# A change to a kernel

A Trainium2 kernel in raw Bass. Each change is traced through the code before it is run; then its result is given, and at the end why.

## The inputs

From the reference program:

~~~python
kernel_name = 'mk_conv_preact_d2_conv_nchw512_r4_bf2af3'
~~~

The reference program's inputs, by name, type and shape:

~~~text
x: float32 [8, 128, 16, 16]
L0_conv_sin: float32 [256, 16]
L0_conv_cos: float32 [256, 16]
L0_conv_w_qkvo: float32 [512, 128]
L0_conv_b_qkvo: float32 [512]
L0_conv_w_lepe: float32 [128, 1, 5, 5]
L0_conv_b_lepe: float32 [128]
L0_conv_w_proj: float32 [128, 128]
L0_conv_b_proj: float32 [128]
L1_conv_norm_w: float32 [128]
L1_conv_norm_b: float32 [128]
L1_conv_W_in: float32 [128, 32]
L1_conv_conv_w: float32 [64, 1, 4]
L1_conv_conv_b: float32 [64]
L1_conv_W_x: float32 [34, 64]
L1_conv_W_dt: float32 [64, 2]
L1_conv_b_dt: float32 [64]
L1_conv_A_log: float32 [64, 16]
L1_conv_D: float32 [64]
L1_conv_W_out: float32 [32, 64]
L1_conv_proj_w: float32 [128, 128]
L1_conv_proj_b: float32 [128]
L1_conv_skip_scale: float32 [1]
~~~

## The kernel

This version passes the check below. Parts that the changes do not touch are left out, as marked.

~~~python
from contextlib import ExitStack
import concourse.bass as bass
from concourse import mybir
F32 = mybir.dt.float32
BF16 = mybir.dt.bfloat16
ALU = mybir.AluOpType
ACT = mybir.ActivationFunctionType
AX_X = mybir.AxisListType.X
P = 128
B, C, H, W = 8, 128, 16, 16
T = H * W
HEADS, HD = 8, 16
Q, CM = 4, 32
DI, DS, DCONV, DTR = 64, 16, 4, 2
GROUPS, DD = 8, 8
KS, PAD = 5, 2
WP = W + 2 * PAD
PATCH = ((0, 0), (0, 1), (0, 3), (1, 3))
PLACES = ((0, 0), (0, 1), (1, -1), (1, 1), (2, 0), (3, -1), (3, 1), (4, 0))
ROUNDS = len(PLACES)
SHIFTS = [y * WP + x for y, x in PATCH]
GN_EPS = LN_EPS = 1e-5
LOADS = 4
# ... lines 24 to 34 left out
CC, CC_COLS = columns([("group", P), ("eps", 1), ("ident", P), ("head", P), ("headq", P), ("rot", P), ("groupsum", P),
                       ("center", P), ("mean", P), ("half", P), ("zeps", 1), ("pick", 4 * P), ("place", P),
                       ("ident32", CM)])
def block_kernel(nc, x, w0, w1, cc, out):
    with ExitStack() as ctx:
        def sb(name, shape, dt=F32):
            return ctx.enter_context(nc.sbuf_tensor(name, shape, dt))
        sems = {}
        def S(name):
            if name not in sems:
                sems[name] = ctx.enter_context(nc.semaphore(name))
            return sems[name]
        X = sb("X", [P, B, T])
        W0s, W1s, CCs = sb("W0s", [P, W0_COLS]), sb("W1s", [P, W1_COLS]), sb("CCs", [P, CC_COLS])
        gst, gmv, gin = sb("gst", [P, B, 6]), sb("gmv", [P, B, 2]), sb("gin", [P, B, 2])
        gavg, gnv, gln, grs, gsq = (sb(n, [P, B, w]) for n, w in
                                    (("gavg", 2), ("gnv", 1), ("gln", 1), ("grs", 1), ("gsq", 1)))
        wpatch = sb("wpatch", [P, Q * ROUNDS, CM])
        wtap = sb("wtap", [P, DI])
        wdt = sb("wdt", [P, P])
# ... lines 55 to 58 left out
        xg0, e_qk, r_qk = sb("xg0", [P, T]), sb("e_qk", [P, 2, T]), sb("r_qk", [P, 2, T])
# ... lines 60 to 66 left out
        QKR = [sb(f"QKR_{j}", [P, 2, T]) for j in range(2)]
        lz, zS = sb("lz", [P, T]), [sb(f"zS_{j}", [P, T]) for j in range(2)]
        KVT, KVM = sb("KVT", [P, 4, P]), [sb(f"KVM_{j}", [P, P]) for j in range(2)]
        u1, u2, u3 = sb("u1", [P, T]), sb("u2", [P, T]), sb("u3", [P, T])
        x1sq, gi, ga, nv, lnv, rs = (sb(n, [P, w]) for n, w in (
            ("x1sq", T), ("gi", 2), ("ga", 2), ("nv", 1), ("lnv", 1), ("rs", 1)))
        xg, sq, lr, rr, xl = (sb(n, [P, T]) for n in ("xg", "sq", "lr", "rr", "xl"))
        XN = [sb(f"XN_{j}", [P, DCONV - 1 + T]) for j in range(2)]
        XN4 = sb("XN4", [P, Q, T])
        xk = [sb(f"xk_{j}", [P, T]) for j in range(2)]
        xs = [sb(f"xs_{j}", [P, 2, T]) for j in range(2)]
        zs = [sb(f"zs_{j}", [P, 2, T]) for j in range(2)]
        ab, rl, lnu, um1, cor, dl1 = (sb(n, [P, 2 * T]) for n in ("ab", "rl", "lnu", "um1", "cor", "dl1"))
        delta = sb("delta", [P, 2 * T])
        du = [sb(f"du_{j}", [P, 2 * T]) for j in range(2)]
        dlt = [sb(f"dlt_{k}", [P, 4, T]) for k in range(LOADS)]
# ... lines 83 to 89 left out
        F0, F1, F2, Y = (ctx.enter_context(nc.psum_tensor(n, [P, 512], F32)) for n in ("F0", "F1", "F2", "Y"))
        DU = ctx.enter_context(nc.psum_tensor("DU", [P, 2, 2, 2 * T], F32))
        def flat(ap):
            return ap.rearrange("p a t -> p (a t)")
        def wt(name, i=0, n=None, rows=P):
            for tile, table in ((W0s, W0), (W1s, W1), (CCs, CC)):
                if name in table:
                    a, w = table[name]
                    n = w if n is None else n
                    return tile[0:rows, a + i:a + i + n]
        def wait(eng, name, count):
            if not isinstance(count, int) or count > 0:
                eng.wait_ge(S(name), count)
# ... lines 103 to 109 left out
        def periods(eng, chains, start, unit, finish):
            weights, front, mid, tail, back = chains
            def run(works, last):
                for s in range(last):
                    segment(works, s)
            def period(b, j, ahead=3, behind=True):
                works = []
                if behind:
                    works.append(begin(back, b - 1, 1 - j))
                if ahead > 0:
                    works.append(begin(tail, b + 1, 1 - j))
                if ahead > 1:
                    works.append(begin(mid, b + 2, j))
                if ahead > 2:
                    works.append(begin(front, b + 3, 1 - j))
                for g in range(GROUPS):
                    seg = iter(range(SIDES * g, SIDES * (g + 1)))
                    unit(b, j, g, lambda: segment(works, next(seg)), ahead > 0)
            f, m, t, w = PROLOGUE
            run([begin(tail, 0, 0, t[0]), begin(mid, 0, 0, m[0]), begin(mid, 1, 1, m[1]), begin(front, 0, 0, f[0]),
                 begin(front, 1, 1, f[1]), begin(front, 2, 0, f[2]), begin(weights, 0, 0, w[0])], 5 * SEGMENTS)
            start()
            period(0, 0, behind=False)
            with eng.Fori(0, (B - 4) // 2) as pair:
                period(2 * pair + 1, 1)
                period(2 * pair + 2, 0)
            for left in (2, 1, 0):
                period(B - 1 - left, (B - 1 - left) % 2, ahead=left)
            finish()
            run([begin(back, B - 1, 1)], SEGMENTS)
        SIDES = 4
        SEGMENTS = SIDES * GROUPS
        IDLE = 100 * SEGMENTS
        PROLOGUE = ((18, 48, 88), (48, 88), (90,), (29,))
        LAG = 1
        LEAD = 2
        v_dram = nc.dram_tensor("v_scratch", [P, WP * WP + SHIFTS[-1]], F32).ap()
        xn_dram = nc.dram_tensor("xn_scratch", [P, DCONV - 1 + T], F32).ap()
        delta_dram = nc.dram_tensor("delta_scratch", [2, DI, 2, 2 * T], F32).ap()
        bc_dram = nc.dram_tensor("bc_scratch", [2, DS, 2 * 2 * T], F32).ap()
# ... lines 150 to 153 left out
        def _(sp):
            sp.dma_start(X[:, 0:1, :], x_dram[:, 0:1, :]).then_inc(S("x0_loaded"), 16)
            cc_first = CC["ident"][0]
            sp.dma_start(CCs[:, 0:cc_first], cc[:, 0:cc_first]).then_inc(S("group_loaded"), 16)
            cc_split = CC["pick"][0]
            sp.dma_start(CCs[:, cc_first:cc_split], cc[:, cc_first:cc_split]).then_inc(S("cc_loaded"), 16)
            sp.dma_start(X[:, 1:, :], x_dram[:, 1:, :]).then_inc(S("x_loaded"), 16)
            sp.dma_start(CCs[:, cc_split:], cc[:, cc_split:]).then_inc(S("w1_loaded"), 16)
            sp.dma_start(W1s[:], w1).then_inc(S("w1_loaded"), 16)
            def front(b, j):
                yield 11
                sp.wait_ge(S("vpad_ready"), b + 1)
                sp.dma_start(v_dram, vpad[:]).then_inc(S("v_out"), 16)
                yield 20
                sp.wait_ge(S("v_out"), 16 * (b + 1))
                for n, off in enumerate(SHIFTS):
                    sp.dma_start(V4[CM * n:CM * n + CM, :, :],
                                 v_dram[:, off:off + WP * WP].rearrange("(q c) n -> c q n", q=Q)).then_inc(
                                     S("v_shifted"), 16)
            def mid(b, j):
                yield 24
                sp.wait_ge(S("xn_ready"), b + 1)
                sp.dma_start(xn_dram, XN[j][:]).then_inc(S("xn_out"), 16)
                yield 24
                sp.wait_ge(S("xn_out"), 16 * (b + 1))
                for k in range(DCONV):
                    sp.dma_start(XN4[CM * k:CM * k + CM, :, :],
                                 xn_dram[:, k:k + T].rearrange("(q c) t -> c q t", q=Q)).then_inc(S("xn_shifted"), 16)
            def spill(b, j):
                sp.wait_ge(S("delta_ready"), b + 1)
                wait(sp, "decay_ready", GROUPS * (b - 1))
                for half in range(2):
                    sp.dma_start(delta_dram[j, :, half, :], delta[DI * half:DI * half + DI, :]).then_inc(
                        S("delta_out"), 16)
            def tail(b, j):
                first = isinstance(b, int) and b == 0
                yield 9
                sp.wait_ge(S("bc_ready"), b + 1)
                sp.dma_start(bc_dram.rearrange("w s (h n) -> h (w s) n", h=2), bc[:]).then_inc(S("bc_out"), 16)
                if first:
                    yield 9
                    spill(b, j)
                yield 11
                sp.wait_ge(S("bc_out"), 16 * (b + 1))
                for which, copies in enumerate((Bs[j], Cs[j])):
                    sp.dma_start(flat(copies[:]), bc_dram[which].unsqueeze(1).broadcast_to(
                        [DS, DD, 2 * 2 * T])).then_inc(S("bc_copied"), 16)
                if not first:
                    yield 14
                    spill(b, j)
            def back(b, j):
                yield 31
                sp.wait_ge(S("f2_read"), b + 2)
                sp.dma_start(out_dram[:, bass.ds(b, 1), :], X[:, bass.ds(b, 1), :]).then_inc(S("stored"), 16)
            def load_delta(b, j, g):
                if g == 0:
                    sp.wait_ge(S("delta_out"), 16 * 2 * (b + 1))
                wait(sp, "decay_ready", GROUPS * b + g - LOADS + 1)
                rows = delta_dram[j, DD * g:DD * g + DD].rearrange("d h n -> d (h n)")
                sp.dma_start(flat(dlt[g % LOADS][:]), rows.unsqueeze(0).broadcast_to([DS, DD, 4 * T])).then_inc(
                    S(f"delta_copied_{g % LOADS}"), 16)
            def start():
                for g in range(LOADS):
                    load_delta(0, 0, g)
            def unit(b, j, g, side, more):
                side()
                side()
                if g + LOADS < GROUPS:
                    load_delta(b, j, g + LOADS)
                elif more:
                    load_delta(b + 1, 1 - j, g + LOADS - GROUPS)
                side()
                side()
            def weights(b, j):
                yield from ()
            periods(sp, (weights, front, mid, tail, back), start, unit, lambda: None)
            sp.wait_ge(S("stored"), 16 * B)
        @block.tensor
        def _(pe):
            mm = nc.tensor.matmul
            def setup():
                pe.wait_ge(S("group_loaded"), 16)
                averages(0, 0, 1, F0)
                pe.wait_ge(S("cc_loaded"), 16)
                pe.wait_ge(S("wqkvo_loaded"), 16)
            def averages(k, lo, hi, bank):
                pe.wait_ge(S("gin_ready"), k + 1)
                mm(bank[:, 0:2 * (hi - lo)], wt("group"), gin[:, lo:hi, :].rearrange("p b s -> p (b s)"),
                   start=True, stop=True).then_inc(S("gavg_done"), 1)
            def weights(b, j):
                yield 3
                averages(1, 1, B, F2)
                yield 9
                pe.wait_ge(S("gavg_ready"), 2)
                pe.wait_ge(S("w0_loaded"), 16)
                pe.wait_ge(S("w1_loaded"), 32)
                mm(F2[:, 0:P], wt("wdt_in", rows=DTR), wt("wdt_out", rows=DTR), start=True, stop=True)
                mm(F2[:, P:P + 1], wt("pw"), wt("lnb"), start=True, stop=True)
                for kg in range(2):
                    last = mm(F2[:, T + P * kg:T + P * kg + P], wt("wout", P * kg, P), wt("center"),
                              start=True, stop=True)
                last.then_inc(S("wprod_done"), 1)
# ... lines 256 to 292 left out
            def mid(b, j):
                for n, (dy, dx) in enumerate(PLACES):
                    yield (0, 0, 4, 5, 6, 6, 7, 7)[n]
                    if n == 0:
                        pe.wait_ge(S("weights_ready"), 1)
                        pe.wait_ge(S("v_shifted"), 16 * len(SHIFTS) * (b + 1))
                        wait(pe, "xl_ready", b)
                    at = dy * WP + dx
                    for q in range(Q):
                        img = V4[:, q, at:at + H * WP].rearrange("p (h w) -> p h w", h=H)
                        last = mm(F1[CM * q:CM * q + CM, 0:T], wpatch[:, ROUNDS * q + n, :],
                                  img[:, :, 0:W],
                                  start=(n == 0), stop=(n == ROUNDS - 1))
                last.then_inc(S("lepe_done"), 1)
                yield 8
                pe.wait_ge(S("kvm_ready"), b + 1)
                pe.wait_ge(S("rope_ready"), b + 1)
                mm(F1[:, T:2 * T], KVM[j][:], QKR[j][:, 0, :], start=True, stop=True).then_inc(S("res_done"), 1)
                yield 12
                pe.wait_ge(S("u3_ready"), b + 1)
                mm(F1[:, 0:T], wt("wproj"), u3[:], start=True, stop=True).then_inc(S("proj_done"), 1)
                yield 15
                pe.wait_ge(S("gi_ready"), b + 1)
                mm(F1[:, T:T + 2], wt("groupsum"), gi[:], start=True, stop=True).then_inc(S("g2_done"), 1)
                yield 19
                pe.wait_ge(S("xg_ready"), b + 1)
                mm(F1[:, 0:T], wt("center"), xg[:], start=True, stop=True).then_inc(S("xc_done"), 1)
                yield 20
                pe.wait_ge(S("sq_ready"), b + 1)
                mm(F1[:, T:2 * T], wt("mean"), sq[:], start=True, stop=True).then_inc(S("var_done"), 1)
            def quarters(half):
                return XN4[:].rearrange("p (a h) t -> p a h t", h=2)[:, :, half, :]
            def tail(b, j):
                yield 4
                pe.wait_ge(S("xn_shifted"), 16 * DCONV * (b + 1))
                wait(pe, "bc_ready", b)
                wait(pe, "f2_read", max(1, b - 1) if isinstance(b, int) else b - 1)
                for half in range(2):
                    last = mm(F2[DI * half:DI * half + DI, :], wtap[:], quarters(half), start=True, stop=True)
                last.then_inc(S("xp_done"), 1)
                yield 5
                pe.wait_ge(S("xs_ready"), b + 1)
                for kg in range(2):
                    for i in range(Q):
                        half, qq = divmod(i, 2)
                        last = mm(F2[CM * i:CM * i + CM, T * kg:T * kg + T], wt("wz", CM * kg, CM),
                                  XN4[:, 2 * qq + half, :], start=True, stop=True)
                last.then_inc(S("z_done"), 1)
                yield 6
                pe.wait_ge(S("zs_ready"), b + 1)
                mm(F2[:], wdt[:], flat(xs[j][:]), start=True, stop=True).then_inc(S("dt_done"), 1)
                yield 8
                pe.wait_ge(S("lnu_ready"), b + 1)
                pe.wait_ge(S("cor_ready"), b + 1)
                mm(F2[0:2 * 2 * DS, :], wt("wBC"), flat(xs[j][:]), start=True, stop=True).then_inc(S("bc_done"), 1)
            def back(b, j):
                yield 16
                pe.wait_ge(S("y2_ready"), b + 1)
                pe.wait_ge(S("xk_ready"), b + 1)
                pe.wait_ge(S("f2_read"), b + 1)
                pe.wait_ge(S("bc_ready"), min(b + 3, B) if isinstance(b, int) else b + 3)
                for kg in range(2):
                    mm(F2[:, 0:T], cwout[:, kg, :], y2[:, kg, :], start=(kg == 0), stop=False)
                mm(F2[:, 0:T], wt("center"), xk[j][:], start=False, stop=True).then_inc(S("xc2_done"), 1)
                yield 24
                pe.wait_ge(S("sq2_ready"), b + 1)
                mm(F2[:, T:2 * T], wt("mean"), sq2[:], start=True, stop=True).then_inc(S("var2_done"), 1)
                yield 28
                pe.wait_ge(S("xl2_ready"), b + 1)
                mm(F2[:, 0:T], wt("pw"), xl2[:], start=True, stop=True).then_inc(S("proj2_done"), 1)
# ... lines 363 to 384 left out
            def start():
                pe.wait_ge(S("du_ready"), 1)
                broadcast_du(0, 0, 0)
# ... lines 388 to 408 left out
        def _(act):
# ... lines 410 to 413 left out
            def setup():
                nc.scalar.preload_act_table_set("natural_log_exp_and_others")
                act.wait_ge(S("group_loaded"), 16)
                deviations(0, 0, 1)
                act.wait_ge(S("cc_loaded"), 16)
                act.wait_ge(S("wqkvo_loaded"), 16)
                act.wait_ge(S("vpad_zero"), 1)
                act.wait_ge(S("borders_zero"), 6)
            def deviations(k, lo, hi):
                act.wait_ge(S("gnv_ready"), k + 1)
                af(gln[:, lo:hi, :], gnv[:, lo:hi, :], ACT.Ln, bias=wt("eps"), scale=-1.0).then_inc(S("gln_ready"), 1)
                act.wait_ge(S("gln_ready"), k + 1)
                af(grs[:, lo:hi, :], gln[:, lo:hi, :], ACT.Exp, scale=-0.5).then_inc(S("grs_ready"), 1)
            def front(b, j):
                yield 2
                act.wait_ge(S("qk_done"), b + 1)
                for i in range(2):
                    bias, src = wt("bqkvo", i, 1), F0[:, T * i:T * i + T]
                    af(e_qk[:, i, :], src, ACT.Exp, bias=bias)
                    af(r_qk[:, i, :], src, ACT.Relu, bias=bias).then_inc(S("qk_act"), 1)
                yield 8
                act.wait_ge(S("q_ready"), b + 1)
                af(Mq[:], wt("headq"), ACT.Copy, scale=qsum[:]).then_inc(S("mq_ready"), 1)
                yield 10
                act.wait_ge(S("vo_done"), b + 1)
                wait(act, "lepe_done", b)
                af(vpad[:, 0:WP * WP].rearrange("p (h w) -> p h w", h=WP)[:, PAD:PAD + H, PAD:PAD + W],
                   F0[:, 0:T].rearrange("p (h w) -> p h w", h=H),
                   ACT.Identity, bias=wt("bqkvo", 2, 1)).then_inc(S("vpad_ready"), 1)
                yield 10
                af(vS[:], F0[:, 0:T], ACT.Identity, bias=wt("bqkvo", 2, 1))
                yield 10
                wait(act, "u3_ready", b - 1)
                af(oS[j][:], F0[:, T:2 * T], ACT.Identity, bias=wt("bqkvo", 3, 1)).then_inc(S("o_ready"), 1)
                yield 14
                act.wait_ge(S("nmx_ready"), b + 1)
                af(Ex[:], F0[:, 0:T], ACT.Exp, bias=nmx[:], accum_out=sumE[:]).then_inc(S("exp_eff"), 1)
                yield 17
                act.wait_ge(S("kk_ready"), b + 1)
                af(Mk[:], wt("head"), ACT.Copy, scale=ksum[:]).then_inc(S("mk_ready"), 1)
                yield 20
                act.wait_ge(S("den_done"), b + 1)
                wait(act, "u1_ready", b - 1)
                af(lz[:], F0[:, 0:T], ACT.Ln, bias=wt("zeps")).then_inc(S("lz_ready"), 1)
                yield 28
                act.wait_ge(S("lz_ready"), b + 1)
                af(zS[j][:], lz[:], ACT.Exp, scale=-1.0).then_inc(S("zS_ready"), 1)
                yield 28
                act.wait_ge(S("kvT_done"), b + 1)
                nc.scalar.copy(flat(KVT[:]), F0[:]).then_inc(S("kvT_ready"), 1)
            def mid(b, j):
                yield 13
                act.wait_ge(S("x1_ready"), b + 1)
                af(x1sq[:].unsqueeze(1), X[:, bass.ds(b, 1), :], ACT.Square, accum_out=gi[:, 1:2]).then_inc(
                    S("gi_ready"), 1)
                yield 16
                act.wait_ge(S("nv_ready"), b + 1)
                af(lnv[:], nv[:], ACT.Ln, bias=wt("eps"), scale=-1.0).then_inc(S("lnv_ready"), 1)
                yield 16
                act.wait_ge(S("lnv_ready"), b + 1)
                af(rs[:], lnv[:], ACT.Exp, scale=-0.5).then_inc(S("rs_ready"), 1)
                yield 18
                act.wait_ge(S("xc_done"), b + 1)
                af(sq[:], F1[:, 0:T], ACT.Square).then_inc(S("sq_ready"), 1)
                yield 20
                act.wait_ge(S("var_done"), b + 1)
                af(lr[:], F1[:, T:2 * T], ACT.Ln, bias=wt("eps")).then_inc(S("lr_ready"), 1)
                yield 20
                act.wait_ge(S("lr_ready"), b + 1)
                af(rr[:], lr[:], ACT.Exp, scale=-0.5).then_inc(S("rr_ready"), 1)
                yield 23
                act.wait_ge(S("xl_ready"), b + 1)
                wait(act, "z_done", b)
                wait(act, "xk_ready", b - 1)
                af(XN[j][:, DCONV - 1:], xl[:], ACT.Identity, bias=wt("lnb")).then_inc(S("xn_ready"), 1)
            def tail(b, j):
                yield 4
                act.wait_ge(S("xp_done"), b + 1)
                wait(act, "y_summed", GROUPS * (b - 1))
                af(flat(xs[j][:]), F2[:], ACT.Silu, bias=wt("convb")).then_inc(S("xs_ready"), 1)
                act.wait_ge(S("z_done"), b + 1)
                wait(act, "y2_ready", b - 1)
                af(flat(zs[j][:]), F2[:], ACT.Silu).then_inc(S("zs_ready"), 1)
                nc.scalar.preload_act_table_set("natural_log_exp_and_others")
                yield 4
                act.wait_ge(S("dt_done"), b + 1)
                wait(act, "delta_ready", b)
                af(rl[:], F2[:], ACT.Relu, bias=wt("bdt"))
                af(ab[:], F2[:], ACT.Abs, bias=wt("bdt")).then_inc(S("abs_ready"), 1)
                yield 4
                act.wait_ge(S("abs_ready"), b + 1)
                af(F2[:], ab[:], ACT.Exp, scale=-1.0).then_inc(S("em_ready"), 1)
                yield 5
                act.wait_ge(S("em_ready"), b + 1)
                wait(act, "cor_ready", b)
                af(um1[:], F2[:], ACT.Identity, bias=1.0)
                yield 5
                wait(act, "dl1_ready", b)
                af(lnu[:], F2[:], ACT.Ln, bias=1.0).then_inc(S("lnu_ready"), 1)
                yield 8
                act.wait_ge(S("bc_done"), b + 1)
                wait(act, "bc_copied", 16 * 2 * b)
                wait(act, "hc_ready", GROUPS * (b - 1))
                nc.scalar.copy(bc[:], F2[0:2 * 2 * DS, :]).then_inc(S("bc_ready"), 1)
                yield 16
                wait(act, "xc2_done", b - 1)
                af(xk[j][:], XN[j][:, DCONV - 1:], ACT.Copy, scale=wt("skip")).then_inc(S("xk_ready"), 1)
            def back(b, j):
                yield 23
                act.wait_ge(S("xc2_done"), b + 1)
                af(sq2[:], F2[:, 0:T], ACT.Square).then_inc(S("sq2_ready"), 1)
                yield 25
                act.wait_ge(S("var2_done"), b + 1)
                af(lr2[:], F2[:, T:2 * T], ACT.Ln, bias=wt("eps")).then_inc(S("lr2_ready"), 1)
                yield 25
                act.wait_ge(S("lr2_ready"), b + 1)
                af(rr2[:], lr2[:], ACT.Exp, scale=-0.5).then_inc(S("rr2_ready"), 1)
            def decay(b, g):
                wait(act, "h_ready", GROUPS * b + g - 3)
                act.wait_ge(S(f"delta_copied_{g % LOADS}"), 16 * (GROUPS // LOADS * b + g // LOADS + 1))
                af(dec[g % 4][:, :, 1:T], dlt[g % LOADS][:, :, 1:T], ACT.Exp, scale=negA[:, g:g + 1]).then_inc(
                    S("decay_ready"), 1)
            def start():
                act.wait_ge(S("negA_ready"), 1)
                for g in range(LEAD):
                    decay(0, g)
            def unit(b, j, g, side, more):
                side()
                side()
                if g + LEAD < GROUPS:
                    decay(b, g + LEAD)
                elif more:
                    decay(b + 1, g + LEAD - GROUPS)
                side()
                side()
            def weights(b, j):
                yield 10
                deviations(1, 1, B)
                yield 23
                act.wait_ge(S("w0_loaded"), 16)
                act.wait_ge(S("w1_loaded"), 32)
                af(negA0[:], wt("alog"), ACT.Exp).then_inc(S("expA"), 1)
# ... lines 556 to 558 left out
        def _(pool):
            tt = nc.gpsimd.tensor_tensor
            nc.gpsimd.memset(vpad[:], 0.0).then_inc(S("vpad_zero"), 1)
            for j in range(2):
                nc.gpsimd.memset(XN[j][:, 0:DCONV - 1], 0.0).then_inc(S("borders_zero"), 1)
            for tile in dec:
                nc.gpsimd.memset(tile[:, :, 0:1], 0.0).then_inc(S("borders_zero"), 1)
            pool.wait_ge(S("w0_loaded"), 16)
            def front(b, j):
                yield 20
                pool.wait_ge(S("kk_ready"), b + 1)
                tt(t1[:], QK[:], wt("cos").unsqueeze(1).broadcast_to([P, 2, T]), ALU.mult).then_inc(S("t1_ready"), 1)
                yield 22
                pool.wait_ge(S("t1_ready"), b + 1)
                pool.wait_ge(S("t2_ready"), b + 1)
                wait(pool, "res_done", b - 1)
                tt(QKR[j][:], t1[:], t2[:], ALU.add).then_inc(S("rope_ready"), 1)
            def mid(b, j):
                yield 10
                pool.wait_ge(S("u2_ready"), b + 1)
                pool.wait_ge(S("o_ready"), b + 1)
                tt(u3[:], u2[:], oS[j][:], ALU.mult).then_inc(S("u3_ready"), 1)
            def tail(b, j):
                yield 8
                pool.wait_ge(S("cor_ready"), b + 1)
                pool.wait_ge(S("lnu_ready"), b + 1)
                tt(dl1[:], lnu[:], cor[:], ALU.subtract).then_inc(S("dl1_ready"), 1)
                yield 12
                pool.wait_ge(S("dl1_ready"), b + 1)
                wait(pool, "delta_out", 16 * 2 * b)
                tt(delta[:], dl1[:], rl[:], ALU.add).then_inc(S("delta_ready"), 1)
                pool.wait_ge(S("delta_ready"), b + 1)
                wait(pool, "du_bc", GROUPS * (b - 1))
                tt(du[j][:], delta[:], flat(xs[j][:]), ALU.mult).then_inc(S("du_ready"), 1)
            def back(b, j):
                yield from ()
            def unit(b, j, g, side, more):
                side()
                side()
                u = GROUPS * b + g
                pool.wait_ge(S("h_ready"), u + 1)
                if g == 0:
                    pool.wait_ge(S("bc_copied"), 16 * 2 * (b + 1))
                tt(hst[g % 4][:], hst[g % 4][:], flat(Cs[j][:]), ALU.mult).then_inc(S("hc_ready"), 1)
                side()
                side()
            def weights(b, j):
                yield from ()
            periods(pool, (weights, front, mid, tail, back), lambda: None, unit, lambda: None)
        @block.vector
        def _(dve):
            v = nc.vector
            def setup():
                statistics(0, 0, 1, F0)
                dve.wait_ge(S("cc_loaded"), 16)
                dve.wait_ge(S("borders_zero"), 6)
            def statistics(k, lo, hi, bank):
                for b in range(lo, hi):
                    dve.wait_ge(S(("x0_loaded", "x_loaded")[k]), 16)
                    v.bn_stats(gst[:, b, :], X[:, b, :]).then_inc(S("gst_ready"), 1)
                for b in range(lo, hi):
                    dve.wait_ge(S("gst_ready"), b + 1)
                    v.bn_aggr(gmv[:, b, :], gst[:, b, :]).then_inc(S("gmv_ready"), 1)
                dve.wait_ge(S("gmv_ready"), hi)
                means = gmv[:, lo:hi, 0:1]
                v.tensor_tensor(gsq[:, lo:hi, :], means, means, ALU.mult).then_inc(S("gsq_ready"), 1)
                v.tensor_copy(gin[:, lo:hi, 0:1], means)
                dve.wait_ge(S("gsq_ready"), 2 * k + 1)
                v.tensor_tensor(gin[:, lo:hi, 1:2], gsq[:, lo:hi, :], gmv[:, lo:hi, 1:2], ALU.add).then_inc(
                    S("gin_ready"), 1)
                dve.wait_ge(S("gavg_done"), k + 1)
                v.tensor_copy(gavg[:, lo:hi, :].rearrange("p b s -> p (b s)"), bank[:, 0:2 * (hi - lo)]).then_inc(
                    S("gavg_ready"), 1)
                dve.wait_ge(S("gavg_ready"), k + 1)
                averages = gavg[:, lo:hi, 0:1]
                v.tensor_tensor(gsq[:, lo:hi, :], averages, averages, ALU.mult).then_inc(S("gsq_ready"), 1)
                dve.wait_ge(S("gsq_ready"), 2 * k + 2)
                v.tensor_tensor(gnv[:, lo:hi, :], gsq[:, lo:hi, :], gavg[:, lo:hi, 1:2], ALU.subtract).then_inc(
                    S("gnv_ready"), 1)
            def weights(b, j):
                yield 0
                statistics(1, 1, B, F2)
                yield 8
                dve.wait_ge(S("w0_loaded"), 16)
                dve.wait_ge(S("w1_loaded"), 32)
                v.tensor_tensor(wpatch[:], wt("ident32").unsqueeze(1).broadcast_to([P, Q * ROUNDS, CM]),
                                wt("wlepe").unsqueeze(2).broadcast_to([P, Q * ROUNDS, CM]), ALU.mult)
                yield 11
                v.tensor_tensor(wtap[:], wt("wxp"), wt("convw"), ALU.mult)
                v.tensor_scalar(dsel[:].rearrange("p a m -> p (a m)"), wt("ident"), wt("D"), None, ALU.mult).then_inc(
                    S("weights_ready"), 1)
                yield 24
                dve.wait_ge(S("wprod_done"), 1)
                v.tensor_tensor(wdt[:], F2[:, 0:P], wt("half"), ALU.mult)
                v.tensor_copy(flat(cwout[:]), F2[:, T:2 * T])
                v.tensor_tensor(bout[:], F2[:, P:P + 1], wt("pb"), ALU.add).then_inc(S("f2_read"), 1)
                yield 24
                dve.wait_ge(S("expA"), 1)
                v.tensor_scalar(negA[:], negA0[:], -1.0, None, ALU.mult).then_inc(S("negA_ready"), 1)
            def front(b, j):
                yield 1
                dve.wait_ge(S("grs_ready"), 1 if isinstance(b, int) and b == 0 else 2)
                wait(dve, "vo_done", b)
                v.tensor_scalar(xg0[:].unsqueeze(1), X[:, bass.ds(b, 1), :], gavg[:, bass.ds(b, 1), 0:1],
                                grs[:, bass.ds(b, 1), :], ALU.subtract, ALU.mult).then_inc(S("xg0_ready"), 1)
                yield 5
                dve.wait_ge(S("qk_act"), 2 * b + 2)
                v.scalar_tensor_tensor(out=QK[:, 0, :], in0=e_qk[:, 0, :], scalar=1.0, in1=r_qk[:, 0, :],
                                       op0=ALU.min, op1=ALU.add, accum_out=qsum[:]).then_inc(S("q_ready"), 1)
                yield 5
                v.scalar_tensor_tensor(out=kraw[:], in0=e_qk[:, 1, :], scalar=1.0, in1=r_qk[:, 1, :],
                                       op0=ALU.min, op1=ALU.add).then_inc(S("k_ready"), 1)
                yield 14
                dve.wait_ge(S("eff_done"), b + 1)
                v.tensor_reduce(nmx[:], F0[:, 0:T], AX_X, ALU.max, negate=True).then_inc(S("nmx_ready"), 1)
                yield 17
                dve.wait_ge(S("exp_eff"), b + 1)
                v.reciprocal(rE[:], sumE[:]).then_inc(S("rE_ready"), 1)
                yield 18
                dve.wait_ge(S("rE_ready"), b + 1)
                dve.wait_ge(S("k_ready"), b + 1)
                v.scalar_tensor_tensor(out=QK[:, 1, :], in0=Ex[:], scalar=rE[:], in1=kraw[:],
                                       op0=ALU.mult, op1=ALU.mult, accum_out=ksum[:]).then_inc(S("kk_ready"), 1)
                yield 20
                dve.wait_ge(S("w0_loaded"), 16)
                dve.wait_ge(S("rot_done"), b + 1)
                v.tensor_tensor(t2[:], F0[:].rearrange("p (a t) -> p a t", a=2),
                                wt("sin").unsqueeze(1).broadcast_to([P, 2, T]), ALU.mult).then_inc(S("t2_ready"), 1)
                yield 31
                dve.wait_ge(S("kv_done"), b + 1)
                wait(dve, "res_done", b - 1)
                v.tensor_tensor(KVM[j][:], F0[:, 0:P], wt("head"), ALU.mult).then_inc(S("kvm_ready"), 1)
            def mid(b, j):
                yield 10
                dve.wait_ge(S("res_done"), b + 1)
                dve.wait_ge(S("zS_ready"), b + 1)
                v.tensor_tensor(u1[:], F1[:, T:2 * T], zS[j][:], ALU.mult).then_inc(S("u1_ready"), 1)
                yield 11
                dve.wait_ge(S("lepe_done"), b + 1)
                dve.wait_ge(S("u1_ready"), b + 1)
                v.scalar_tensor_tensor(out=u2[:], in0=F1[:, 0:T], scalar=wt("blepe"), in1=u1[:],
                                       op0=ALU.add, op1=ALU.add).then_inc(S("u2_ready"), 1)
                yield 14
                dve.wait_ge(S("proj_done"), b + 1)
                xb = X[:, bass.ds(b, 1), :]
                v.scalar_tensor_tensor(out=xb, in0=F1[:, 0:T].unsqueeze(1), scalar=wt("bproj"), in1=xb,
                                       op0=ALU.add, op1=ALU.add, accum_out=gi[:, 0:1]).then_inc(S("x1_ready"), 1)
                yield 17
                dve.wait_ge(S("g2_done"), b + 1)
                v.tensor_copy(ga[:], F1[:, T:T + 2]).then_inc(S("ga_ready"), 1)
                yield 17
                dve.wait_ge(S("ga_ready"), b + 1)
                v.scalar_tensor_tensor(out=nv[:], in0=ga[:, 0:1], scalar=ga[:, 0:1], in1=ga[:, 1:2],
                                       op0=ALU.mult, op1=ALU.subtract).then_inc(S("nv_ready"), 1)
                yield 19
                dve.wait_ge(S("rs_ready"), b + 1)
                wait(dve, "xc_done", b)
                v.tensor_scalar(xg[:].unsqueeze(1), X[:, bass.ds(b, 1), :], ga[:, 0:1], rs[:], ALU.subtract,
                                ALU.mult).then_inc(S("xg_ready"), 1)
                yield 22
                dve.wait_ge(S("rr_ready"), b + 1)
                v.scalar_tensor_tensor(out=xl[:], in0=F1[:, 0:T], scalar=wt("lnw"), in1=rr[:],
                                       op0=ALU.mult, op1=ALU.mult).then_inc(S("xl_ready"), 1)
            def tail(b, j):
                yield 6
                dve.wait_ge(S("lnu_ready"), b + 1)
                wait(dve, "dl1_ready", b)
                v.scalar_tensor_tensor(out=cor[:], in0=um1[:], scalar=1.0, in1=F2[:],
                                       op0=ALU.subtract, op1=ALU.subtract).then_inc(S("cor_ready"), 1)
            def back(b, j):
                yield 4
                dve.wait_ge(S("y_summed"), GROUPS * (b + 1))
                v.tensor_tensor(flat(y2[:]), Y[:], flat(zs[j][:]), ALU.mult).then_inc(S("y2_ready"), 1)
                yield 27
                dve.wait_ge(S("rr2_ready"), b + 1)
                v.scalar_tensor_tensor(out=xl2[:], in0=F2[:, 0:T], scalar=wt("lnw"), in1=rr2[:],
                                       op0=ALU.mult, op1=ALU.mult).then_inc(S("xl2_ready"), 1)
                yield 31
                dve.wait_ge(S("proj2_done"), b + 1)
                xb = X[:, bass.ds(b, 1), :]
                v.scalar_tensor_tensor(out=xb, in0=F2[:, 0:T].unsqueeze(1), scalar=bout[:], in1=xb,
                                       op0=ALU.add, op1=ALU.add).then_inc(S("f2_read"), 1)
            def unit(b, j, g, side, more):
                u = GROUPS * b + g
                steps = flat(DU[:, g % 2])
# ... lines 744 to 758 left out
def kernel(**inputs):
# ... lines 760 to 770 left out
    def col(v):
        return v.reshape(-1, 1)
    wlepe = np.zeros((len(PATCH), CM, Q, ROUNDS), f)
    placed = set()
    for n, (py, px) in enumerate(PLACES):
# ... lines 776 to 781 left out
    w0 = pack(W0, W0_COLS, {
# ... lines 783 to 785 left out
        "cos": np.tile(a["L0_conv_cos"].T, (HEADS, 1)), "sin": np.tile(a["L0_conv_sin"].T, (HEADS, 1))})
    W_in, W_x, W_out = a["L1_conv_W_in"], a["L1_conv_W_x"], a["L1_conv_W_out"]
    wout = np.zeros((P, 2, P), f)
    wz = np.zeros((DCONV, CM, DI), f)
    wz[DCONV - 1] = W_in[DI:].T
    for kg in range(2):
# ... lines 792 to 799 left out
    w1 = pack(W1, W1_COLS, {
        "lnw": col(a["L1_conv_norm_w"]), "lnb": col(a["L1_conv_norm_b"]), "wxp": np.tile(W_in[:DI].T, (DCONV, 1)),
# ... lines 802 to 830 left out
    for name, v in (("x", a["x"]), ("w0", w0), ("w1", w1), ("cc", cc)):
        arrays[name] = np.ascontiguousarray(v)
        args.append(nc.dram_tensor(name, v.shape, mybir.dt.from_np(v.dtype), kind="ExternalInput").ap())
    out = nc.dram_tensor("out", (B, C, H, W), F32, kind="ExternalOutput").ap()
# ... lines 835 to 838 left out
~~~

## The check

Each version is built for the chip and then run in the instruction-level simulator with its race detector on. The run must end, and the outputs must be finite and agree with the reference within bounds. A version can fail by a data race, a semaphore race, a deadlock, NaN or inf, wrong values, a read of memory that it has not written, or a refusal by the build. The simulator fills memory that was never written with NaN and refuses most reads of bytes that still belong to an earlier tile. The race detector takes semaphore waits and drains, with what follows from them, as order. Queue order serves between TensorE's matmuls and transposes, except in the row-tile case below; on another engine it does not order a compute instruction's write after an earlier compute instruction's read, whatever the distance. It also counts as data races, when nothing orders them, two engines on one PSUM bank and 32-partition quadrant, reads included; two matmuls from different row tiles of one tiling mode into one bank and quadrant; and two Pool instructions in which different Q7 cores both read or both write the same 16 partitions, the cores being counted from each operand's start partition. A wait on an engine's compute instruction covers its earlier compute instructions. Most reads of SBUF or PSUM bytes last written under another tensor's name are refused, padding included.

## Change 1, to the kernel above

~~~diff
--- before.py
+++ after.py
@@ -47,8 +47,8 @@
         X = sb("X", [P, B, T])
         W0s, W1s, CCs = sb("W0s", [P, W0_COLS]), sb("W1s", [P, W1_COLS]), sb("CCs", [P, CC_COLS])
         gst, gmv, gin = sb("gst", [P, B, 6]), sb("gmv", [P, B, 2]), sb("gin", [P, B, 2])
-        gavg, gnv, gln, grs, gsq = (sb(n, [P, B, w]) for n, w in
-                                    (("gavg", 2), ("gnv", 1), ("gln", 1), ("grs", 1), ("gsq", 1)))
+        gavg, gnv, gln, grs, gsq, gms = (sb(n, [P, B, w]) for n, w in
+                                    (("gavg", 2), ("gnv", 1), ("gln", 1), ("grs", 1), ("gsq", 1), ("gms", 1)))
         wpatch = sb("wpatch", [P, Q * ROUNDS, CM])
         wtap = sb("wtap", [P, DI])
         wdt = sb("wdt", [P, P])
@@ -68,8 +68,8 @@
         lz, zS = sb("lz", [P, T]), [sb(f"zS_{j}", [P, T]) for j in range(2)]
         KVT, KVM = sb("KVT", [P, 4, P]), [sb(f"KVM_{j}", [P, P]) for j in range(2)]
         u1, u2, u3 = sb("u1", [P, T]), sb("u2", [P, T]), sb("u3", [P, T])
-        x1sq, gi, ga, nv, lnv, rs = (sb(n, [P, w]) for n, w in (
-            ("x1sq", T), ("gi", 2), ("ga", 2), ("nv", 1), ("lnv", 1), ("rs", 1)))
+        x1sq, gi, ga, nv, lnv, rs, ms = (sb(n, [P, w]) for n, w in (
+            ("x1sq", T), ("gi", 2), ("ga", 2), ("nv", 1), ("lnv", 1), ("rs", 1), ("ms", 1)))
         xg, sq, lr, rr, xl = (sb(n, [P, T]) for n in ("xg", "sq", "lr", "rr", "xl"))
         XN = [sb(f"XN_{j}", [P, DCONV - 1 + T]) for j in range(2)]
         XN4 = sb("XN4", [P, Q, T])
@@ -140,7 +140,7 @@
         SIDES = 4
         SEGMENTS = SIDES * GROUPS
         IDLE = 100 * SEGMENTS
-        PROLOGUE = ((18, 48, 88), (48, 88), (90,), (29,))
+        PROLOGUE = ((18, 48, 80), (44, 74), (88,), (29,))
         LAG = 1
         LEAD = 2
         v_dram = nc.dram_tensor("v_scratch", [P, WP * WP + SHIFTS[-1]], F32).ap()
@@ -174,14 +174,14 @@
                 yield 24
                 sp.wait_ge(S("xn_ready"), b + 1)
                 sp.dma_start(xn_dram, XN[j][:]).then_inc(S("xn_out"), 16)
-                yield 24
+                yield 28
                 sp.wait_ge(S("xn_out"), 16 * (b + 1))
                 for k in range(DCONV):
                     sp.dma_start(XN4[CM * k:CM * k + CM, :, :],
                                  xn_dram[:, k:k + T].rearrange("(q c) t -> c q t", q=Q)).then_inc(S("xn_shifted"), 16)
             def spill(b, j):
+                wait(sp, "decay_ready", GROUPS * (b - 1))
                 sp.wait_ge(S("delta_ready"), b + 1)
-                wait(sp, "decay_ready", GROUPS * (b - 1))
                 for half in range(2):
                     sp.dma_start(delta_dram[j, :, half, :], delta[DI * half:DI * half + DI, :]).then_inc(
                         S("delta_out"), 16)
@@ -205,28 +205,14 @@
                 yield 31
                 sp.wait_ge(S("f2_read"), b + 2)
                 sp.dma_start(out_dram[:, bass.ds(b, 1), :], X[:, bass.ds(b, 1), :]).then_inc(S("stored"), 16)
-            def load_delta(b, j, g):
-                if g == 0:
-                    sp.wait_ge(S("delta_out"), 16 * 2 * (b + 1))
-                wait(sp, "decay_ready", GROUPS * b + g - LOADS + 1)
-                rows = delta_dram[j, DD * g:DD * g + DD].rearrange("d h n -> d (h n)")
-                sp.dma_start(flat(dlt[g % LOADS][:]), rows.unsqueeze(0).broadcast_to([DS, DD, 4 * T])).then_inc(
-                    S(f"delta_copied_{g % LOADS}"), 16)
-            def start():
-                for g in range(LOADS):
-                    load_delta(0, 0, g)
             def unit(b, j, g, side, more):
                 side()
                 side()
-                if g + LOADS < GROUPS:
-                    load_delta(b, j, g + LOADS)
-                elif more:
-                    load_delta(b + 1, 1 - j, g + LOADS - GROUPS)
                 side()
                 side()
             def weights(b, j):
                 yield from ()
-            periods(sp, (weights, front, mid, tail, back), start, unit, lambda: None)
+            periods(sp, (weights, front, mid, tail, back), lambda: None, unit, lambda: None)
             sp.wait_ge(S("stored"), 16 * B)
         @block.tensor
         def _(pe):
@@ -330,16 +316,19 @@
                 for half in range(2):
                     last = mm(F2[DI * half:DI * half + DI, :], wtap[:], quarters(half), start=True, stop=True)
                 last.then_inc(S("xp_done"), 1)
+                first = isinstance(b, int) and b == 0
+                bank = Y if first else F2
                 yield 5
-                pe.wait_ge(S("xs_ready"), b + 1)
+                if not first:
+                    pe.wait_ge(S("xs_ready"), b + 1)
                 for kg in range(2):
                     for i in range(Q):
                         half, qq = divmod(i, 2)
-                        last = mm(F2[CM * i:CM * i + CM, T * kg:T * kg + T], wt("wz", CM * kg, CM),
+                        last = mm(bank[CM * i:CM * i + CM, T * kg:T * kg + T], wt("wz", CM * kg, CM),
                                   XN4[:, 2 * qq + half, :], start=True, stop=True)
                 last.then_inc(S("z_done"), 1)
                 yield 6
-                pe.wait_ge(S("zs_ready"), b + 1)
+                pe.wait_ge(S("xs_ready" if first else "zs_ready"), b + 1)
                 mm(F2[:], wdt[:], flat(xs[j][:]), start=True, stop=True).then_inc(S("dt_done"), 1)
                 yield 8
                 pe.wait_ge(S("lnu_ready"), b + 1)
@@ -425,6 +414,10 @@
                 act.wait_ge(S("gln_ready"), k + 1)
                 af(grs[:, lo:hi, :], gln[:, lo:hi, :], ACT.Exp, scale=-0.5).then_inc(S("grs_ready"), 1)
             def front(b, j):
+                yield 1
+                act.wait_ge(S("gms_ready"), 1 if isinstance(b, int) and b == 0 else 2)
+                af(xg0[:].unsqueeze(1), X[:, bass.ds(b, 1), :], ACT.Identity, bias=gms[:, bass.ds(b, 1), :],
+                   scale=grs[:, bass.ds(b, 1), :]).then_inc(S("xg0_ready"), 1)
                 yield 2
                 act.wait_ge(S("qk_done"), b + 1)
                 for i in range(2):
@@ -463,6 +456,7 @@
                 nc.scalar.copy(flat(KVT[:]), F0[:]).then_inc(S("kvT_ready"), 1)
             def mid(b, j):
                 yield 13
+                act.wait_ge(S("gms_ready"), 2)
                 act.wait_ge(S("x1_ready"), b + 1)
                 af(x1sq[:].unsqueeze(1), X[:, bass.ds(b, 1), :], ACT.Square, accum_out=gi[:, 1:2]).then_inc(
                     S("gi_ready"), 1)
@@ -472,6 +466,11 @@
                 yield 16
                 act.wait_ge(S("lnv_ready"), b + 1)
                 af(rs[:], lnv[:], ACT.Exp, scale=-0.5).then_inc(S("rs_ready"), 1)
+                yield 17
+                act.wait_ge(S("gms_ready"), 2)
+                act.wait_ge(S("ms_ready"), b + 1)
+                af(xg[:].unsqueeze(1), X[:, bass.ds(b, 1), :], ACT.Identity, bias=ms[:], scale=rs[:]).then_inc(
+                    S("xg_ready"), 1)
                 yield 18
                 act.wait_ge(S("xc_done"), b + 1)
                 af(sq[:], F1[:, 0:T], ACT.Square).then_inc(S("sq_ready"), 1)
@@ -487,13 +486,15 @@
                 wait(act, "xk_ready", b - 1)
                 af(XN[j][:, DCONV - 1:], xl[:], ACT.Identity, bias=wt("lnb")).then_inc(S("xn_ready"), 1)
             def tail(b, j):
+                first = isinstance(b, int) and b == 0
                 yield 4
+                nc.scalar.preload_act_table_set("silu_and_others")
                 act.wait_ge(S("xp_done"), b + 1)
                 wait(act, "y_summed", GROUPS * (b - 1))
                 af(flat(xs[j][:]), F2[:], ACT.Silu, bias=wt("convb")).then_inc(S("xs_ready"), 1)
                 act.wait_ge(S("z_done"), b + 1)
                 wait(act, "y2_ready", b - 1)
-                af(flat(zs[j][:]), F2[:], ACT.Silu).then_inc(S("zs_ready"), 1)
+                af(flat(zs[j][:]), (Y if first else F2)[:], ACT.Silu).then_inc(S("zs_ready"), 1)
                 nc.scalar.preload_act_table_set("natural_log_exp_and_others")
                 yield 4
                 act.wait_ge(S("dt_done"), b + 1)
@@ -515,6 +516,10 @@
                 wait(act, "bc_copied", 16 * 2 * b)
                 wait(act, "hc_ready", GROUPS * (b - 1))
                 nc.scalar.copy(bc[:], F2[0:2 * 2 * DS, :]).then_inc(S("bc_ready"), 1)
+                if first:
+                    yield 10
+                    for g in range(LOADS):
+                        load_delta(0, 0, g)
                 yield 16
                 wait(act, "xc2_done", b - 1)
                 af(xk[j][:], XN[j][:, DCONV - 1:], ACT.Copy, scale=wt("skip")).then_inc(S("xk_ready"), 1)
@@ -528,6 +533,13 @@
                 yield 25
                 act.wait_ge(S("lr2_ready"), b + 1)
                 af(rr2[:], lr2[:], ACT.Exp, scale=-0.5).then_inc(S("rr2_ready"), 1)
+            def load_delta(b, j, g):
+                if g == 0:
+                    act.wait_ge(S("delta_out"), 16 * 2 * (b + 1))
+                wait(act, "decay_ready", GROUPS * b + g - LOADS + 1)
+                rows = delta_dram[j, DD * g:DD * g + DD].rearrange("d h n -> d (h n)")
+                act.dma_start(flat(dlt[g % LOADS][:]), rows.unsqueeze(0).broadcast_to([DS, DD, 4 * T])).then_inc(
+                    S(f"delta_copied_{g % LOADS}"), 16)
             def decay(b, g):
                 wait(act, "h_ready", GROUPS * b + g - 3)
                 act.wait_ge(S(f"delta_copied_{g % LOADS}"), 16 * (GROUPS // LOADS * b + g // LOADS + 1))
@@ -544,6 +556,10 @@
                     decay(b, g + LEAD)
                 elif more:
                     decay(b + 1, g + LEAD - GROUPS)
+                if g + LOADS < GROUPS:
+                    load_delta(b, j, g + LOADS)
+                elif more:
+                    load_delta(b + 1, 1 - j, g + LOADS - GROUPS)
                 side()
                 side()
             def weights(b, j):
@@ -574,16 +590,17 @@
                 wait(pool, "res_done", b - 1)
                 tt(QKR[j][:], t1[:], t2[:], ALU.add).then_inc(S("rope_ready"), 1)
             def mid(b, j):
-                yield 10
+                yield 8
                 pool.wait_ge(S("u2_ready"), b + 1)
                 pool.wait_ge(S("o_ready"), b + 1)
                 tt(u3[:], u2[:], oS[j][:], ALU.mult).then_inc(S("u3_ready"), 1)
             def tail(b, j):
-                yield 8
+                if isinstance(b, int) and b == 0:
+                    return
+                yield 9
                 pool.wait_ge(S("cor_ready"), b + 1)
-                pool.wait_ge(S("lnu_ready"), b + 1)
                 tt(dl1[:], lnu[:], cor[:], ALU.subtract).then_inc(S("dl1_ready"), 1)
-                yield 12
+                yield 11
                 pool.wait_ge(S("dl1_ready"), b + 1)
                 wait(pool, "delta_out", 16 * 2 * b)
                 tt(delta[:], dl1[:], rl[:], ALU.add).then_inc(S("delta_ready"), 1)
@@ -610,6 +627,7 @@
             v = nc.vector
             def setup():
                 statistics(0, 0, 1, F0)
+                offsets(0, 0, 1)
                 dve.wait_ge(S("cc_loaded"), 16)
                 dve.wait_ge(S("borders_zero"), 6)
             def statistics(k, lo, hi, bank):
@@ -635,10 +653,15 @@
                 dve.wait_ge(S("gsq_ready"), 2 * k + 2)
                 v.tensor_tensor(gnv[:, lo:hi, :], gsq[:, lo:hi, :], gavg[:, lo:hi, 1:2], ALU.subtract).then_inc(
                     S("gnv_ready"), 1)
+            def offsets(k, lo, hi):
+                dve.wait_ge(S("grs_ready"), k + 1)
+                v.scalar_tensor_tensor(out=gms[:, lo:hi, :], in0=gavg[:, lo:hi, 0:1], scalar=-1.0,
+                                       in1=grs[:, lo:hi, :], op0=ALU.mult, op1=ALU.mult).then_inc(S("gms_ready"), 1)
             def weights(b, j):
                 yield 0
                 statistics(1, 1, B, F2)
-                yield 8
+                yield 11
+                offsets(1, 1, B)
                 dve.wait_ge(S("w0_loaded"), 16)
                 dve.wait_ge(S("w1_loaded"), 32)
                 v.tensor_tensor(wpatch[:], wt("ident32").unsqueeze(1).broadcast_to([P, Q * ROUNDS, CM]),
@@ -656,11 +679,6 @@
                 dve.wait_ge(S("expA"), 1)
                 v.tensor_scalar(negA[:], negA0[:], -1.0, None, ALU.mult).then_inc(S("negA_ready"), 1)
             def front(b, j):
-                yield 1
-                dve.wait_ge(S("grs_ready"), 1 if isinstance(b, int) and b == 0 else 2)
-                wait(dve, "vo_done", b)
-                v.tensor_scalar(xg0[:].unsqueeze(1), X[:, bass.ds(b, 1), :], gavg[:, bass.ds(b, 1), 0:1],
-                                grs[:, bass.ds(b, 1), :], ALU.subtract, ALU.mult).then_inc(S("xg0_ready"), 1)
                 yield 5
                 dve.wait_ge(S("qk_act"), 2 * b + 2)
                 v.scalar_tensor_tensor(out=QK[:, 0, :], in0=e_qk[:, 0, :], scalar=1.0, in1=r_qk[:, 0, :],
@@ -689,11 +707,11 @@
                 wait(dve, "res_done", b - 1)
                 v.tensor_tensor(KVM[j][:], F0[:, 0:P], wt("head"), ALU.mult).then_inc(S("kvm_ready"), 1)
             def mid(b, j):
-                yield 10
+                yield 8
                 dve.wait_ge(S("res_done"), b + 1)
                 dve.wait_ge(S("zS_ready"), b + 1)
                 v.tensor_tensor(u1[:], F1[:, T:2 * T], zS[j][:], ALU.mult).then_inc(S("u1_ready"), 1)
-                yield 11
+                yield 8
                 dve.wait_ge(S("lepe_done"), b + 1)
                 dve.wait_ge(S("u1_ready"), b + 1)
                 v.scalar_tensor_tensor(out=u2[:], in0=F1[:, 0:T], scalar=wt("blepe"), in1=u1[:],
@@ -710,21 +728,28 @@
                 dve.wait_ge(S("ga_ready"), b + 1)
                 v.scalar_tensor_tensor(out=nv[:], in0=ga[:, 0:1], scalar=ga[:, 0:1], in1=ga[:, 1:2],
                                        op0=ALU.mult, op1=ALU.subtract).then_inc(S("nv_ready"), 1)
-                yield 19
+                yield 18
                 dve.wait_ge(S("rs_ready"), b + 1)
-                wait(dve, "xc_done", b)
-                v.tensor_scalar(xg[:].unsqueeze(1), X[:, bass.ds(b, 1), :], ga[:, 0:1], rs[:], ALU.subtract,
-                                ALU.mult).then_inc(S("xg_ready"), 1)
+                wait(dve, "xg_ready", b)
+                v.scalar_tensor_tensor(out=ms[:], in0=ga[:, 0:1], scalar=-1.0, in1=rs[:],
+                                       op0=ALU.mult, op1=ALU.mult).then_inc(S("ms_ready"), 1)
                 yield 22
                 dve.wait_ge(S("rr_ready"), b + 1)
                 v.scalar_tensor_tensor(out=xl[:], in0=F1[:, 0:T], scalar=wt("lnw"), in1=rr[:],
                                        op0=ALU.mult, op1=ALU.mult).then_inc(S("xl_ready"), 1)
             def tail(b, j):
-                yield 6
+                yield 9
                 dve.wait_ge(S("lnu_ready"), b + 1)
                 wait(dve, "dl1_ready", b)
                 v.scalar_tensor_tensor(out=cor[:], in0=um1[:], scalar=1.0, in1=F2[:],
                                        op0=ALU.subtract, op1=ALU.subtract).then_inc(S("cor_ready"), 1)
+                if isinstance(b, int) and b == 0:
+                    dve.wait_ge(S("cor_ready"), 1)
+                    v.tensor_tensor(dl1[:], lnu[:], cor[:], ALU.subtract).then_inc(S("dl1_ready"), 1)
+                    dve.wait_ge(S("dl1_ready"), 1)
+                    v.tensor_tensor(delta[:], dl1[:], rl[:], ALU.add).then_inc(S("delta_ready"), 1)
+                    dve.wait_ge(S("delta_ready"), 1)
+                    v.tensor_tensor(du[j][:], delta[:], flat(xs[j][:]), ALU.mult).then_inc(S("du_ready"), 1)
             def back(b, j):
                 yield 4
                 dve.wait_ge(S("y_summed"), GROUPS * (b + 1))
~~~

### Trace

1. The diff, in order.
- SBUF gains `gms` [P,8,1] and `ms` [P,1], a few bytes.
- `PROLOGUE` changes: fronts at 18/48/80, mids at 44/74, tail at 88.
- SP: the `mid` XN4 load moves to 28. The waits in `spill` swap. `load_delta` and `start` leave.
- PE `tail`: z of image 0 goes to bank Y, and dt then waits `xs_ready`.
- ACT `front` gains xg0 and `mid` gains xg, with `gms_ready` waits. `tail` preloads silu, reads Y for image 0 and issues four loads at 10. `load_delta` arrives in `unit`.
- Pool: u3 moves to 8. `tail` returns for image 0, and is otherwise at 9 and 11 without the `lnu_ready` wait.
- DVE: `offsets` is added and xg0 is removed. u1 moves 10→8, u2 11→8, and ms replaces xg at 18. cor moves 6→9, with dl1, delta and du for image 0.

2. xg0 on ACT. The removed `wait(dve, "vo_done", b)` protected PE's reads of xg0. Does anything replace it? ACT `front(b-1)` runs `act.wait_ge(S("vo_done"), b + 1)` at 10 for its own image, which is count b. `front(b)` comes later in ACT's stream: 28 precedes 49 in the prologue. The wait stands before the new write, so the WAR is closed. X's load is covered, since `gms_ready` follows DVE's statistics, which waited `x0_loaded` or `x_loaded`. `grs` is ACT-written and returns through `grs_ready`→`offsets`→`gms_ready`, a semaphore path.

3. `gms_ready` reaches 1 in `setup` and 2 at DVE `weights` 29+11=40. The second needs `grs_ready` 2 from ACT at 39, which follows `gnv_ready` 2 from DVE at 29. ACT asks for 2 at 49, so there is no cycle. The two increments write gms[:,0:1] and gms[:,1:8], and both come from DVE. As operands, ACTIVATE takes per-partition bias and scale pointers (the Trainium skill's ScalarE page), and Identity is filler in every table set.

4. xg on ACT. RAW on ms is closed by `ms_ready`. RAW on rs: DVE waited `rs_ready` before ms, so it is ordered. WAR on ms: `wait(dve, "xg_ready", b)`. WAR on xg and on rs: ACT waits `xc_done` b+1 at 18, and PE waited `xg_ready` before that matmul, so xg had finished before the next image's rs and xg. WAR on ga: DVE's xl waits `rr_ready`, which descends from `var_done`, sq, `xc_done` and xg.

5. Image 0 through bank Y. Can PE's first Y accumulation meet ACT's read? The zs activation precedes ACT's rl, ab and lnu. Image 0's du needs cor, which needs `lnu_ready`, and a wait on a compute instruction covers that engine's earlier compute instructions. Y's first real use comes behind du. The dt matmul overwrites F2 after `xs_ready`, so the xs read is over, and z no longer lies in F2. No conflict shows here.

6. Mixed incrementers. `dl1_ready`, `delta_ready` and `du_ready` take count 1 from DVE and later counts from Pool. Pool's dl1 for image 1 waits `cor_ready` 2, and DVE's cor(1) follows dl1, delta and du of image 0 in DVE order, so those are covered. The dropped `lnu_ready` wait is implied, since cor itself waits `lnu_ready` b+1. An empty generator is already handled, as `yield from ()` is used elsewhere.

7. `load_delta` on ACT. For g+4 the wait is 8b+g+1, the decay that read that slot. decay(b, g+2) was issued before it, so the count can be met. At g=4 ACT waits `delta_out` 32(b+2) before segment 18, while SP spills at 14. In the prologue the first loads are at 98, the spill is at 97, and `bc_ready` comes from ACT at 96. Each slot has its own semaphore and one load in flight. The swapped spill waits are both still met.

8. The moved DVE yields. Period 0 starts tail(1) and mid(2), with `works` in the order back, tail, mid, front. PE at segment 8 has one piece each of tail and mid. Tail: `yield 8`, `pe.wait_ge(S("lnu_ready"), b + 1)`, `pe.wait_ge(S("cor_ready"), b + 1)`, the wBC matmul. Mid: `yield 8`, then `mm(F1[:, T:2 * T], KVM[j][:], ...).then_inc(S("res_done"), 1)`. With works taken in list order, wBC's wait stands ahead of the res matmul in PE's stream.

9. What does PE wait for? `cor_ready` 2, from DVE's tail(1), now at segment 9. What precedes it on DVE? Segment 8 of mid(2): `yield 8`, `dve.wait_ge(S("res_done"), b + 1)`, which is `res_done` 3, for u1. Image 2's res matmul is the one behind PE's `cor_ready` 2 wait. DVE cannot reach segment 9 before segment 8 passes, and PE cannot issue res before wBC's wait passes. That is a cycle of two engines.

10. Could `res_done` 3 come from elsewhere? It has one incrementer, the mid matmul, once per image. Images 0 and 1 ran in the prologue, giving 2. Could `cor_ready` 2? Only cor increments it. In the old code cor was at 6 and u1 at 10, so cor(1) came first and no cycle existed.

11. Does the prologue escape? mid(0) has res and u1 at 52, and mid(1) has them at 82. tail(0) has wBC at 96 and cor at 97. DVE at 96 holds mid(1)'s xl, which needs `rr_ready` from ACT at 94, fed by PE at 94. So the prologue passes, and period 0 is the first place where tail and mid share segment numbers.

12. `segment`, `begin` and part of DVE's and PE's `unit` are left out. The order inside one segment is taken from the order in which `works` is filled; only the reverse order would put res before wBC. Hidden unit lines cannot reorder DVE's segments 8 and 9, as `next(seg)` is monotone.

13. Weighing: memory orders and semaphore counts close at steps 2 to 7. The forecast is a hang in period 0, with PE on `cor_ready` 2 and DVE on `res_done` 3, on every schedule if works are taken in list order. The remaining doubt is the unseen `segment`.

Verdict before the run: it deadlocks (chance of passing: 27 in 100).

### Result

The version deadlocked.

~~~text
DeadlockException: Deadlock detected!
simulate(): machine quiescent with 9 timeline(s) still parked — deadlock:
  Core 0: PE waits for DVE, DVE waits for PE.
  The program has branches, so an instruction said to be still to come may never run.
  Core 0: PE is stuck at I-532 (Matmult, kernel.py:336): cor_ready (Sem161) is 1 and must be >= 2. DVE I-2661 (TensorScalarPtr, kernel.py:744) would add 1, but comes 5 instructions after I-2654, where DVE is stuck; 4 more instructions would add to it.
  Core 0: DVE is stuck at I-2654 (EventSemaphore, just before kernel.py:713): res_done (Sem146) is 2 and must be >= 3. PE I-535 (Matmult, kernel.py:296) would add 1, but comes 2 instructions after I-532, where PE is stuck; 3 more instructions would add to it.
  Core 0: ACT is stuck at I-1583 (EventSemaphore, just before kernel.py:518): bc_done (Sem162) is 1 and must be >= 2. PE I-532 (Matmult, kernel.py:336) would add 1, but PE is stuck at it; 4 more instructions would add to it.
  Core 0: PL is stuck at I-2251 (EventSemaphore, just before kernel.py:596): u2_ready (Sem206) is 2 and must be >= 3. DVE I-2658 (TensorScalarPtr, kernel.py:717) would add 1, but comes 3 instructions after I-2654, where DVE is stuck; 3 more instructions would add to it.
  Core 0: SP is stuck at I-102 (DMACopy, kernel.py:192): bc_ready (Sem111) is 1 and must be >= 2. ACT I-1584 (TensorCopy, kernel.py:518) would add 1, but comes 1 instruction after I-1583, where ACT is stuck; 4 more instructions would add to it.
~~~

## Trying a fix

Steps 8 and 9 found it. PE I-532, the wBC matmul, needs `cor_ready` 2 and holds 1; DVE I-2654, before u1, needs `res_done` 3 and holds 2, from PE I-535. Moving cor to 9 behind u1 at 8 closed the cycle; cor must precede u1.

~~~diff
--- before.py
+++ after.py
@@ -739,5 +739,5 @@
                                        op0=ALU.mult, op1=ALU.mult).then_inc(S("xl_ready"), 1)
             def tail(b, j):
-                yield 9
+                yield 7
                 dve.wait_ge(S("lnu_ready"), b + 1)
                 wait(dve, "dl1_ready", b)
~~~

At segment 7 cor(b+1) stands before u1(b+2), whatever the order inside a segment. It needs `lnu_ready` from ACT segment 5 and an older `dl1_ready`, so wBC, then res, then u1 can pass. In the prologue cor(0) runs at 95, after lnu at 93 and dt at 94. Memory waits are unchanged. The risk is a later fault in the moved loads, xg or mixed semaphores, or in an unprinted PE or DVE unit line; the recount found none. Chance of passing: 78 in 100.

The patched version passed the check.

The run confirms that `cor` at segment 7 breaks the cycle and that no later fault shows in the simulator; the patched version was not run on a chip. The patch cures the fault by order of issue and adds no wait. It keeps u1 and u2 at 8 and gives up only the later place of `cor`, with image 0's dl1, delta and du, which now run at 95 instead of 97. The try's words that `cor` must precede u1 hold only while wBC stands ahead of res in PE's stream. No other printed place needs mending.

## Why change 1 failed

Each engine's stream is in order, so two engines hang when each one's wait stands before the increment that the other needs. The rule comes from the code and the message. Before the change, `cor` at 6 preceded u1 at 10 on DVE, which protected PE's wBC at 8.

A chip would hang too (not run): the Trainium skill's hang page lists unsatisfiable semaphore waits as a cause.

The trace in hindsight. Steps 8 to 10 decided it: the pair PE and DVE and both counts were forecast there. Recounted: wBC of image 0 at 88+8=96, `cor` at 88+9=97 in the failing version and 88+7=95 in the patched version, res of image 1 at 74+8=82, `gms_ready` at 29+11=40.

Step 11's conclusion that the prologue passes holds, but its last clause is loose. The tail of image 0 (from 88) and the mid of image 1 (from 74) already overlap in the prologue, 14 segments apart; period 0 is the first place where their pieces with the same yield number share a segment.

The result settles the doubt in step 12: wBC does precede res in PE's stream. That order was a guess about left-out lines.

To carry over. When a software-pipelined schedule moves work between segment numbers, list for each engine the waits and increments of the images that overlap in a period or in the prologue, and check that no cycle of two or more engines forms in which each waits before issuing what the next one needs. Include two pieces in one segment.
